# A change to a kernel

A Trainium2 kernel in raw Bass. Each change is traced through the code before it is run; then its result is given, and at the end why.

## The inputs

From the reference program:

~~~python
kernel_name = 'mk_vit_tower_d1_tok_img768_r4_be7ed4'
~~~

The reference program's inputs, by name, type and shape:

~~~text
x: float32 [64, 224, 224, 3]
L0_tok_W: float32 [768, 192]
L0_tok_b: float32 [192]
L0_attn_Wq: float32 [192, 192]
L0_attn_Wk: float32 [192, 192]
L0_attn_Wv: float32 [192, 192]
L0_attn_Wproj: float32 [192, 192]
L0_ffn_Wr: float32 [192, 8]
L0_ffn_w1: float32 [8, 192, 768]
L0_ffn_w3: float32 [8, 192, 768]
L0_ffn_w2: float32 [8, 768, 192]
L0_ffn_s1: float32 [192, 768]
L0_ffn_s3: float32 [192, 768]
L0_ffn_s2: float32 [768, 192]
~~~

## The kernel

This version passes the check below. Parts that the changes do not touch are left out, as marked.

~~~python
from contextlib import ExitStack
import numpy as np
import concourse.bass as bass
from concourse import mybir
ALU = mybir.AluOpType
ACT = mybir.ActivationFunctionType
AX = mybir.AxisListType
F32 = mybir.dt.float32
F16 = mybir.dt.float16
U32 = mybir.dt.uint32
I32 = mybir.dt.int32
B, GRID, PATCH = 64, 14, 16
S = GRID * GRID
N = B * S
D, NH, HD = 192, 12, 16
# ... lines 16 to 18 left out
UT = 4 * TP
UNITS = N // UT
PER = N // 128
E, INNER = 8, 768
MI = INNER // 128
CAP = -(-N * 2 * 5 // (E * 4))
SLOTS = E * CAP
EU = CAP // UT
KD = D // 2
# ... lines 28 to 30 left out
SCORE_SCALE = float(np.sqrt(2.0)) / 4.0
# ... lines 32 to 36 left out
assert CAP % UT == 0 and UNITS % 2 == 0
NEAR = 128
FAR = S - NEAR
HELD = 64
LAST = FAR - HELD
# ... lines 42 to 50 left out
class Tally:
    def __init__(self):
        self.base, self.n = 0, 0
    def step(self, ins, sem):
        self.n += 1
        ins.then_inc(sem, 1)
# ... lines 57 to 59 left out
    def enter(self, j, per):
        self.start, self.per = self.base + self.n, per
        self.base, self.n = self.start + j * per, 0
# ... lines 63 to 69 left out
TURNS = {
# ... lines 71 to 75 left out
    "last": PREV,
    "end": PREV,
}
KINDS = tuple(TURNS)
# ... lines 80 to 87 left out
XR = CAP // 8 - 3 * XT
XU = 3 * XT + XR
XUNITS = E * CAP // XU
SPARE = XU
def fills(kind, u, pos):
    def jobs(kind, before=99):
        return sum(1 for p in TURNS[kind] if p % NB == pos % NB and p < before)
    count = sum(jobs(k) for k in KINDS[:KINDS.index(kind)]) + jobs(kind, pos) + 1
    if kind == "mid":
        return count + (u - 1) * jobs("mid")
    return count + ((MIDS - 1) * jobs("mid") if KINDS.index(kind) > KINDS.index("mid") else 0)
# ... lines 99 to 102 left out
def parts_of(kind):
    return (kind in ("first", "mid", "late", "last"), kind in ("pro", "first", "mid", "late"),
            kind in ("mid", "late", "last", "end"), kind in ("pre", "pro", "first", "mid"))
# ... lines 106 to 113 left out
def closing_turns(turn):
    turn("mid", UNITS - 3, (UNITS - 4) // 2, 1)
    turn("late", UNITS - 2, (UNITS - 3) // 2, 0)
    turn("last", UNITS - 1, (UNITS - 2) // 2, 1)
# ... lines 118 to 149 left out
def attention(nc, dram):
    with ExitStack() as ctx:
        def sb(name, shape, dt=F32):
            return ctx.enter_context(nc.sbuf_tensor(name, shape, dt))
        def sem(name):
            return ctx.enter_context(nc.semaphore(name))
        def ps(name):
            return ctx.enter_context(nc.psum_tensor(name, [128, 512], F32))
# ... lines 158 to 175 left out
        qk = sb("qk", [128, 4, 2, NH * QW + HD], F16)
        qk_t = [sb(f"qk_t{s}", [128, NH * QKU + PAD], F16) for s in range(2)]
# ... lines 178 to 198 left out
        consts_in, zeroed, zero_set = sem("consts_in"), sem("zeroed"), sem("zero_set")
# ... lines 200 to 213 left out
        constants = ((w_tok, "w_tok"), (bias, "bias"), (w_qkv, "w_qkv"), (w_proj, "w_proj"),
                     (w_route, "w_route"), (rope, "rope"), (ident, "ident"), (causal, "causal"))
        @block.sync
        def _(sp):
            for s in range(2):
                sp.dma_start(patches[s][:, 0:KP * UT], dram["patches"][s * 128:(s + 1) * 128, :]).then_inc(patches_in[s], 16)
            for dst, src in constants:
                sp.dma_start(dst[:], dram[src]).then_inc(consts_in, 16)
# ... lines 222 to 276 left out
        def _(act):
# ... lines 278 to 282 left out
            def turn(kind, u, prior, slot):
# ... lines 284 to 295 left out
                for n in range(PAIRS):
# ... lines 297 to 313 left out
                    if n in (4, 5) and has_next:
# ... lines 315 to 318 left out
                        for t in range(2):
                            last = nc.scalar.copy(v[prev][:, 2 * (n - 4) + t, :, 0:HD],
                                                  bank[pos % NB][:, t * D:(t + 1) * D]
                                                  .rearrange("p (h d) -> p h d", h=NH))
                        last.then_inc(free[pos % NB], 1)
# ... lines 324 to 356 left out
        def _(dve):
            chain = Tally()
            def step(ins):
                chain.step(ins, vec)
            def settle():
                dve.wait_ge(vec, chain.value)
# ... lines 363 to 381 left out
            dve.wait_ge(consts_in, 16 * len(constants))
            tables = rope[:].rearrange("p (a c f) -> p a c f", a=2, c=2)
            def spread_of(which, src):
                settle()
                for t in range(4):
                    step(nc.vector.bn_stats(stats[:, which, t, :], src[:, t, :]))
                settle()
                dve.sem_inc(spacer, 1)
                for t in range(4):
                    step(nc.vector.bn_aggr(moments[:, which, t, :], stats[:, which, t, :]))
                settle()
                nc.vector.tensor_scalar(spread[:, which, :], moments[:, which, :, 1], EPS, None, ALU.add)\
                  .then_inc(spread_ready, 1)
            def norm(which, nth, src, dst, ready):
                dve.wait_ge(rstd_ready, nth)
                for t in range(4):
                    nc.vector.tensor_scalar(dst[:, t, :], src[:, t, :], moments[:, which, t, 0:1],
                                            rstd[:, which, t:t + 1], ALU.subtract, ALU.mult).then_inc(ready, 1)
            def multiply_x(u, n):
                dve.wait_ge(copied_out, PAIRS * u + n + 1)
                nc.vector.scalar_tensor_tensor(x_product[:, n % 2], x_pair[:, n % 4, 0], SCORE_SCALE / 2,
                                               x_pair[:, n % 4, 1], ALU.mult, ALU.mult).then_inc(multiplied_x, 1)
            def weigh(u, n):
                dve.wait_ge(crossed, PAIRS * u + n + 1)
                dve.wait_ge(inverted, PAIRS * u + n + 1)
                nc.vector.tensor_tensor(weights[:, n % 4], weights[:, n % 4], over(recip[:, n % 2], [128, 2, PACKED]),
                                        ALU.mult).then_inc(weighted, 1)
            def floor(u, n):
                dve.wait_ge(weighted, PAIRS * u + n + 1)
                masked = weights[:, n % 4, :, 0:MASKED]
                nc.vector.scalar_tensor_tensor(masked, masked, FLOOR, over(causal[:], [128, 2, MASKED]),
                                               ALU.max, ALU.mult).then_inc(floored, 1)
            def outputs(u, image):
                sums = y_sum[image][:, 0:2 * NH * VW].rearrange("p (h d) -> p h d", d=VW)
                dve.wait_ge(attended, PAIRS * u + PAIRS // 2 * (image + 1))
                step(nc.vector.tensor_scalar(den[:, 0, :], sums[:, :, HD], 1e-6, None, ALU.max))
                settle()
                step(nc.vector.reciprocal(den[:, 1, :], den[:, 0, :]))
                settle()
                out = y[:, 2 * image:2 * image + 2, :, :].rearrange("p t h d -> p (t h) d")
                nc.vector.tensor_tensor(out, sums[:, :, 0:HD], den[:, 1, :].unsqueeze(2).to_broadcast([128, 2 * NH, HD]),
                                        ALU.mult).then_inc(y_ready, 1)
            def turn(kind, u, prior, slot):
# ... lines 425 to 429 left out
                for n in range(PAIRS):
# ... lines 431 to 456 left out
                    if n in (3, 4) and has_next:
                        shape = [128, 2 * NH, 2, HD // 2]
                        for i in range(2):
# ... lines 460 to 464 left out
                            step(nc.vector.tensor_tensor(by_cos[i][:], src, over(tables[:, i, 0, :], shape), ALU.mult))
                            step(nc.vector.tensor_tensor(by_sin[i][:], src, over(tables[:, i, 1, :], shape), ALU.mult))
                        settle()
                        for i in range(2):
                            t = 2 * (n - 3) + i
                            step(nc.vector.tensor_tensor(rotated[:, t, :, 0:HD // 2], by_cos[i][:, :, 0, :],
                                                         by_sin[i][:, :, 1, :], ALU.subtract))
                            step(nc.vector.tensor_tensor(rotated[:, t, :, HD // 2:HD], by_cos[i][:, :, 1, :],
                                                         by_sin[i][:, :, 0, :], ALU.add))
# ... lines 474 to 483 left out
                    if n == 5 and has_prev:
                        out_of(PROJ)
                        dve.wait_ge(h_kept, u)
                        step(nc.vector.tensor_tensor(h2[prev][:], h2[prev][:], h[prev][:], ALU.add))
# ... lines 488 to 492 left out
                    if n == 11 and has_tokens:
                        dve.wait_ge(free[TOK[-1] % NB], fills(kind, u, TOK[-1]))
                        nc.vector.tensor_tensor(h_new[slot][:], h_new[slot][:], over(bias[:], [128, 4, D]), ALU.add)\
# ... lines 496 to 503 left out
            with dve.Fori(0, (MIDS - 1) // 2) as j:
                chain.enter(j, VECTOR_STEPS)
                turn("mid", 2 * j + 1, j, 1)
                turn("mid", 2 * j + 2, j, 0)
            chain.leave((MIDS - 1) // 2)
            closing_turns(turn)
        @block.gpsimd
        def _(pool):
            pool.wait_ge(presets, 22)
            pool.wait_ge(consts_in, 16 * len(constants))
# ... lines 514 to 517 left out
            def cross(u, n, opens):
# ... lines 519 to 522 left out
                nc.gpsimd.tensor_tensor(weights[:, n % 4], weights[:, n % 4], x_pair[:, n % 4, ::-1], ALU.mult)\
# ... lines 524 to 535 left out
        def _(pe):
            pe.wait_ge(consts_in, 16 * len(constants))
# ... lines 538 to 542 left out
            def turn(kind, u, prior, slot):
# ... lines 544 to 553 left out
                def transposed(jobs, src):
                    for k, pos in enumerate(jobs):
                        out = room(pos)
                        for t, (at, rows) in enumerate(zip(TILE_AT, TILE_ROWS)):
                            last = nc.tensor.transpose(out[0:KD, at:at + rows], src[0:rows, t, k * KD:(k + 1) * KD],
                                                       ident[0:rows, 0:rows])
                        last.then_inc(full[pos % NB], 1)
                def product(out, lhs, t, rhs, width):
                    for k in range(2):
                        last = nc.tensor.matmul(out, wide(lhs, k, t), rhs[:, k, 0:width], start=(k == 0), stop=(k == 1))
                    return last
                def tokens(n):
                    pos, at = TOK[n // 2], n % 2 * D
                    out = room(pos) if n % 2 == 0 else bank[pos % NB]
                    for i in range(KP):
                        last = nc.tensor.matmul(out[:, at:at + D], wide(patches[slot], i, n), tok_w[:, i, :],
                                                start=(i == 0), stop=(i == KP - 1))
                    if n % 2:
                        last.then_inc(full[pos % NB], 1)
                for n in range(PAIRS):
# ... lines 574 to 594 left out
                    if n in (4, 5) and has_next:
                        pos = VV[n - 4]
                        out = room(pos)
                        for c in range(2):
                            last = product(out[:, c * D:(c + 1) * D], normed_t, 2 * (n - 4) + c, qkv_w[:, :, 2 * D:3 * D], D)
                        last.then_inc(full[pos % NB], 1)
# ... lines 601 to 603 left out
                    if n == 5 and has_prev:
                        copied(YT)
                        for k, pos in enumerate(PROJ):
                            out = room(pos)
                            for c in range(2):
                                last = product(out[:, c * D:(c + 1) * D], y_t, 2 * k + c, proj_w, D)
                            last.then_inc(full[pos % NB], 1)
                    if n in (7, 8) and has_tokens:
                        if n == 7:
                            if kind == "mid":
                                pe.wait_ge(patches_in[slot], 16 * (prior + 3 - slot))
                            else:
                                pe.wait_ge(patches_in[slot], 16 * (u // 2 + 2))
                        tokens(n - 7)
                    if n == 9 and has_prev:
                        pe.wait_ge(x2_ready, 4 * u)
                        for pos, turn_part in zip(X2T, (turn_near, turn_far)):
                            out = room(pos)
                            for t, (at, rows) in enumerate(zip(TILE_AT, TILE_ROWS)):
                                last = turn_part(nc, out[:, at:at + rows], x2[prev][0:rows, t, :], ident[0:rows, 0:rows])
                            last.then_inc(full[pos % NB], 1)
                    if n == 11 and has_tokens:
                        tokens(2)
                        tokens(3)
                    if n == 11 and has_prev:
                        pos = X2T[0]
                        pe.wait_ge(free[pos % NB], fills(kind, u, pos))
                        out = room(ROUTE[0])[0:E, 0:UT]
                        nc.tensor.matmul(out, route_w[:, 0], x2_t[prev][:, 0:UT], start=True, stop=False)
                        last = nc.tensor.matmul(out, route_w[0:D - 128, 1], x2_t[prev][0:D - 128, UT:2 * UT],
                                                start=False, stop=True)
                        last.then_inc(full[ROUTE[0] % NB], 1)
            def scores(kind, u, n, qk_t):
                image, at = n // (PAIRS // 2), 2 * (n % (PAIRS // 2))
                if kind != "first" or n >= 2:
                    pe.wait_ge(copied_out, PAIRS * u + n - 1)
                first = image * QKS
                for part in range(3):
                    for c, head in enumerate((at, at + 1)):
                        p = QW * (head % 2)
                        out = score[n % 2][:, c, :]
                        q = qk_t[p:p + QR, head // 2 * QKU + first:]
                        k = qk_t[p:p + QR, (NH // 2 + head // 2) * QKU + first:]
                        if part == 0:
                            nc.tensor.matmul(out[:, LAST:PACKED], k[:, 0:NEAR], q[:, 0:S], start=True, stop=True)
                        elif part == 1:
                            nc.tensor.matmul(out[HELD:128, LAST:LAST + HELD], k[:, NEAR:NEAR + HELD],
                                             q[:, NEAR:NEAR + HELD], start=True, stop=True)
                        else:
                            last = nc.tensor.matmul(out[:, 0:LAST], k[:, NEAR:2 * NEAR], q[:, NEAR + HELD:S], start=True,
                                                    stop=True)
                last.then_inc(scored, 1)
            def attend(kind, u, n, v, held):
                image, at = n // (PAIRS // 2), 2 * (n % (PAIRS // 2))
                pe.wait_ge(floored, PAIRS * u + n + 1)
                if at == 0 and kind != "first":
                    pe.wait_ge(y_ready, 2 * u + image - 1)
                out = y_sum[image][:, 0:2 * NH * VW].rearrange("p (b h d) -> p b h d", b=2, d=VW)
                for c, head in enumerate((at, at + 1)):
                    w = weights[:, n % 4, c]
                    near, far = v[:, 2 * image, head, :], v[0:FAR, 2 * image + 1, head, :]
                    both = held[:, image, :, head * VW:(head + 1) * VW]
                    nc.tensor.matmul(out[0:HELD, :, head, :], w[:, LAST:LAST + HELD], both, start=True, stop=False)
                    nc.tensor.matmul(out[HELD:128, 0, head, :], w[:, LAST + HELD:MASKED], near, start=True, stop=True)
                    nc.tensor.matmul(out[0:HELD, 1, head, :], w[:, MASKED:MASKED + HELD], near, start=False, stop=True)
                    nc.tensor.matmul(out[HELD:FAR, 1, head, :], w[:, MASKED + HELD:PACKED], near, start=True, stop=False)
                    last = nc.tensor.matmul(out[HELD:FAR, 1, head, :], w[0:FAR, 0:LAST], far, start=False, stop=True)
                last.then_inc(attended, 1)
            turns(pe, turn)
def routing(nc, dram, slot_of, entry, T):
    ROUNDS, TRIALS, CHUNKS = 15, 3, 128 // E
    CUT = N // CHUNKS // 8
    with ExitStack() as ctx:
        def sb(name, shape, dt=F32):
            return ctx.enter_context(nc.sbuf_tensor(name, shape, dt))
        def sem(name):
            return ctx.enter_context(nc.semaphore(name))
        full3 = [128, E, PER]
        probs, first, second, keep, key, scratch, running, carry = (
            sb(n, full3) for n in ("probs", "first_choice", "second_choice", "keep", "key", "scratch", "running", "carry"))
# ... lines 684 to 696 stand in the diff
        enough = sb("enough", [128, TRIALS], I32)
        count = sb("count", [128, TRIALS])
        total = ctx.enter_context(nc.psum_tensor("total", [128, 512], F32))
        offset = ctx.enter_context(nc.psum_tensor("offset", [128, 2, 512], F32))
        (logits_in, bits_in, consts_in, entry_in, shifted, powered, vec, keyed, keys_out, keys_in, compared, totalled,
         settled, level_out, levels_in, enlarged, ranked, summed, spacer) = map(sem, (
             "logits_in", "bits_in", "route_consts_in", "entry_in", "shifted", "powered", "route_steps", "keyed", "keys_out",
             "keys_in", "compared", "totalled", "settled", "level_out", "levels_in", "enlarged", "ranked", "prefix_summed",
             "route_spacer"))
        block = ctx.enter_context(nc.Block())
        constants = ((rank, "rank"), (same, "same"), (before, "before"), (base, "base"))
        @block.sync
        def _(sp):
            sp.dma_start(probs[:], dram["logits"].rearrange("e (p t) -> p e t", p=128)).then_inc(logits_in, 16)
            for dst, src in constants:
                sp.dma_start(dst[:], dram[src]).then_inc(consts_in, 16)
            sp.dma_start(bits[:], dram["bits"]).then_inc(bits_in, 16)
            sp.dma_start(entry[:], dram["entry"]).then_inc(entry_in, 16)
            sp.wait_ge(keyed, 1)
            sp.dma_start(dram["keys"].rearrange("e (p t) -> p e t", p=128), key[:]).then_inc(keys_out, 16)
            sp.wait_ge(keys_out, 16)
            sp.dma_start(by_expert[:], dram["keys"].rearrange("e (c x) -> (e c) x", c=CHUNKS)).then_inc(keys_in, 16)
            load_weights(sp, dram, T, E)
            sp.wait_ge(settled, 1)
            sp.dma_start(dram["level"], level[:]).then_inc(level_out, 16)
            sp.wait_ge(level_out, 16)
            each = dram["level"].rearrange("(e c) x -> c e x", c=CHUNKS)[0:1]
            sp.dma_start(levels[:], each.to_broadcast([128, E, 2])).then_inc(levels_in, 16)
            sp.wait_ge(T.raw_in, 48)
        @block.scalar
        def _(act):
            act.wait_ge(shifted, 1)
            nc.scalar.activation(probs[:], probs[:], ACT.Exp).then_inc(powered, 1)
            act.wait_ge(T.raw_in, 48)
            weights_hi(nc, T, 0)
        @block.gpsimd
        def _(pool):
            n = 0
            pool.wait_ge(T.weights_hi, 3)
            for raw, hi, lo, last in lower_parts(T, 0):
                nc.gpsimd.tensor_scalar(raw, raw, WEIGHT_SCALE, None, ALU.mult).then_inc(enlarged, 1)
                pool.wait_ge(enlarged, n + 1)
                ins = nc.gpsimd.tensor_tensor(lo, raw, hi, ALU.subtract).then_inc(enlarged, 1)
                pool.wait_ge(enlarged, n + 2)
                n += 2
                if last:
# ... lines 743 to 760 stand in the diff
        @block.vector
        def _(dve):
            chain = Tally()
            def step(ins):
                chain.step(ins, vec)
                dve.wait_ge(vec, chain.value)
            def tt(out, a, b, op):
                step(nc.vector.tensor_tensor(out, a, b, op))
            def ts(out, a, s1, s2, op0, op1=None):
                step(nc.vector.tensor_scalar(out, a, s1, s2, op0, op1) if op1 is not None
                     else nc.vector.tensor_scalar(out, a, s1, None, op0))
            def per_token(x):
                return x[:].unsqueeze(1).to_broadcast(full3)
            def per_expert(x):
                return x.unsqueeze(2).to_broadcast(full3)
            def flat(x):
                return x[:].rearrange("p e t -> p (e t)")
            def fold(out, src, op):
                tt(scratch[:, 0:4], src[:, 0:4], src[:, 4:8], op)
                tt(scratch[:, 4:6], scratch[:, 0:2], scratch[:, 2:4], op)
                tt(out[:], scratch[:, 4], scratch[:, 5], op)
            def choose(out, top):
                fold(top, probs, ALU.max)
                tt(out[:], probs[:], per_token(top), ALU.is_equal)
                tt(out[:], out[:], per_expert(rank[:]), ALU.mult)
# ... lines 786 to 792 stand in the diff
            step(nc.vector.memset(carry[:], 1.0))
            step(nc.vector.memset(carry[:, :, 0], 0.0))
            step(nc.vector.memset(level[:], 0))
            dve.wait_ge(logits_in, 16)
            fold(top, probs, ALU.max)
            nc.vector.tensor_tensor(probs[:], probs[:], per_token(top), ALU.subtract).then_inc(shifted, 1)
            dve.wait_ge(powered, 1)
            fold(norm, probs, ALU.add)
            step(nc.vector.reciprocal(norm[:], norm[:]))
            tt(probs[:], probs[:], per_token(norm), ALU.mult)
            dve.wait_ge(consts_in, 16 * len(constants))
            choose(first, w1)
            step(nc.vector.scalar_tensor_tensor(probs[:], first[:], -2.0, probs[:], ALU.mult, ALU.add))
            choose(second, w2)
            tt(norm[:], w1[:], w2[:], ALU.add)
            ts(norm[:], norm[:], 1e-9, None, ALU.max)
            step(nc.vector.reciprocal(norm[:], norm[:]))
            tt(w1[:], w1[:], norm[:], ALU.mult)
            tt(w2[:], w2[:], norm[:], ALU.mult)
            tt(key[:], first[:], per_token(w1), ALU.mult)
            tt(scratch[:], second[:], per_token(w2), ALU.mult)
            tt(key[:], key[:], scratch[:], ALU.add)
            tt(scratch[:], first[:], second[:], ALU.add)
            nc.vector.scalar_tensor_tensor(key[:], scratch[:], -1.0, key[:], ALU.add, ALU.add).then_inc(keyed, 1)
            dve.wait_ge(entry_in, 16)
# ... lines 818 to 835 stand in the diff
                    if t < TRIALS - 1:
# ... lines 837 to 845 stand in the diff
            tt(scratch[:], key[:], per_expert(least), ALU.is_gt)
            tt(key[:], key[:], per_expert(least), ALU.is_equal)
            ranks(0, key)
            tt(place[:], room, offset[:, 0, 0:E], ALU.subtract)
            tt(running[:], running[:], per_expert(place[:]), ALU.is_le)
            tt(running[:], running[:], key[:], ALU.mult)
            tt(keep[:], running[:], scratch[:], ALU.add)
            ranks(1, keep)
            tt(place[:], base[:], offset[:, 1, 0:E], ALU.add)
            tt(running[:], running[:], per_expert(place[:]), ALU.add)
            tt(running[:], running[:], keep[:], ALU.mult)
            slots = slot_of[:].rearrange("p (t c) -> p t c", c=2)
            for c, choice in enumerate((first, second)):
                tt(choice[:], choice[:], running[:], ALU.mult)
                fold(best, choice, ALU.add)
                ts(slots[:, :, c], best[:], float(SLOTS), None, ALU.add)
TOKEN_SCALE, WEIGHT_SCALE, HIDDEN_SCALE = 2.0 ** 6, 2.0 ** 6, 2.0 ** 4
WHOLE = tuple((t * 128, 128) for t in range(ST // 128))
SHORT = tuple((t * 128, 128) for t in range(TAIL // 128))
ROUTED = tuple((t * XT, XT) for t in range(3)) + ((3 * XT, XR),)
assert TAIL == 256 and SHARED % 2 == 1 and XUNITS == 8 * E and ROUTED[-1][0] + XR == XU
def columns_of(tiles):
    return tiles[-1][0] + tiles[-1][1]
class FfnTensors:
    pass
def ffn_weights(ctx, nc):
    def sb(name, shape, dt=F32):
        return ctx.enter_context(nc.sbuf_tensor(f"ffn_{name}", shape, dt))
    T = FfnTensors()
    T.raw = [sb(f"raw{n}", [128, 2 * INNER]) for n in (1, 3)] + [sb("raw2", [128, MI * D])]
    T.w_hi = [[sb(f"w{n}_hi{s}", [128, 2 * INNER], F16) for n in (1, 3)] + [sb(f"w2_hi{s}", [128, MI * D], F16)]
              for s in range(2)]
    T.w_lo = [[sb(f"w{n}_lo{s}", [128, 2 * INNER], F16) for n in (1, 3)] + [sb(f"w2_lo{s}", [128, MI * D], F16)]
              for s in range(2)]
    T.raw_in, T.weights_hi, T.weights_lo = (
        ctx.enter_context(nc.semaphore(n)) for n in ("raw_in", "weights_hi", "weights_lo"))
    return T
def ffn_units(ctx, nc, T):
    def sb(name, shape, dt=F32):
        return ctx.enter_context(nc.sbuf_tensor(f"ffn_{name}", shape, dt))
    T.near_hi, T.near_lo, T.far, T.far_again = (
        [sb(f"tokens_{name}{s}", [128, ST], F16) for s in range(2)] for name in ("near_hi", "near_lo", "far", "far_again"))
    T.silu = sb("silu", [128, 2, ST])
    T.hidden = sb("hidden", [128, 2, ST])
    T.hidden_hi = [sb(f"hidden_hi{s}", [128, MI, ST], F16) for s in range(2)]
    T.hidden_lo = [sb(f"hidden_lo{s}", [128, MI, ST], F16) for s in range(2)]
    T.gate, T.up, T.out = (
        [ctx.enter_context(nc.psum_tensor(f"ffn_{name}{b}", [128, 512], F32)) for b in range(2)]
        for name in ("gate", "up", "out"))
    (T.gated, T.silued, T.multiplied, T.hi_ready, T.lo_ready, T.out_full, T.out_used, T.tokens_hi, T.tokens_lo) = (
        ctx.enter_context(nc.semaphore(n)) for n in (
            "gated", "silued", "multiplied", "hi_ready", "lo_ready", "out_full", "out_used", "tokens_hi", "tokens_lo"))
def load_weights(sp, dram, T, e):
    for dst, src in zip(T.raw, ("w1", "w3", "w2")):
        sp.dma_start(dst[:], dram[src][bass.ds(e * 128, 128), :]).then_inc(T.raw_in, 16)
def weights_hi(nc, T, ws):
    for raw, hi in zip(T.raw, T.w_hi[ws]):
        nc.scalar.activation(hi[:], raw[:], ACT.Copy, scale=WEIGHT_SCALE).then_inc(T.weights_hi, 1)
def lower_parts(T, ws):
    near, far, whole = slice(0, INNER), slice(INNER, 2 * INNER), slice(0, MI * D)
    for n, parts in enumerate(((near, far), (near, far), (whole,))):
        for part in parts:
            yield T.raw[n][:, part], T.w_hi[ws][n][:, part], T.w_lo[ws][n][:, part], part is parts[-1]
def weights_lo(nc, T, ws):
    for raw, hi, lo, last in lower_parts(T, ws):
        ins = nc.vector.scalar_tensor_tensor(lo, raw, WEIGHT_SCALE, hi, ALU.mult, ALU.subtract)
        if last:
            ins.then_inc(T.weights_lo, 1)
def tokens_hi(nc, T, slot, near, far, n):
    nc.scalar.activation(T.near_hi[slot][:, 0:n], near, ACT.Copy, scale=TOKEN_SCALE).then_inc(T.tokens_hi, 1)
    nc.scalar.activation(T.far_again[slot][D - 128:128, 0:n], far[D - 128:128], ACT.Copy, scale=TOKEN_SCALE)
    nc.scalar.activation(T.far[slot][:, 0:n], far, ACT.Copy, scale=TOKEN_SCALE).then_inc(T.tokens_hi, 1)
def tokens_lo(nc, dve, T, g, slot, near, far, n):
    dve.wait_ge(T.tokens_hi, 2 * g + 2)
    nc.vector.scalar_tensor_tensor(T.near_lo[slot][:, 0:n], near, TOKEN_SCALE, T.near_hi[slot][:, 0:n],
                                   ALU.mult, ALU.subtract).then_inc(T.tokens_lo, 1)
    low = T.far[slot][D - 128:128, 0:n]
    nc.vector.scalar_tensor_tensor(low, far, TOKEN_SCALE, low, ALU.mult, ALU.subtract).then_inc(T.tokens_lo, 1)
def tensor_pair(nc, pe, T, g, slot, ws, n, pair):
    if pair == 0:
# ... lines 926 to 944 left out
def tensor_out(nc, pe, T, g, slot, ws, tiles, third):
# ... lines 946 to 950 left out
    for k in range(third * share, (third + 1) * share):
# ... lines 952 to 960 left out
        last = nc.tensor.matmul(out, lo, w_hi[:, m, :], start=False, stop=(m == MI - 1))
        if m == MI - 1 and c == per - 1:
            last.then_inc(T.out_full, 1)
# ... lines 964 to 977 left out
def vector_unit(nc, dve, T, g, slot, n, split):
# ... lines 979 to 982 left out
    for m in range(MI):
        dve.wait_ge(T.silued, MI * g + m + 1)
        dve.wait_ge(T.lo_ready, MI * g + m + 1)
        nc.vector.scalar_tensor_tensor(T.hidden[:, m % 2, 0:n], T.up[m % 2][:, 0:n],
                                       HIDDEN_SCALE / (TOKEN_SCALE * WEIGHT_SCALE), T.silu[:, m % 2, 0:n],
                                       ALU.mult, ALU.mult).then_inc(T.multiplied, 1)
# ... lines 989 to 1011 left out
def closing(e, i, last):
    return isinstance(e, int) and e == E - 1 and i >= last
def ffn(nc, dram, T, slot_of, entry):
    with ExitStack() as ctx:
        def sb(name, shape, dt=F32):
            return ctx.enter_context(nc.sbuf_tensor(name, shape, dt))
        def sem(name):
            return ctx.enter_context(nc.semaphore(name))
# ... lines 1020 to 1027 left out
        turned = [ctx.enter_context(nc.psum_tensor(f"turned{k}", [128, 512], F32)) for k in range(2)]
# ... lines 1029 to 1074 left out
        def _(pool):
# ... lines 1076 to 1095 left out
            def scatter(v, i):
# ... lines 1097 to 1099 left out
                for t, (_, height) in enumerate(ROUTED):
                    nc.gpsimd.indirect_dma_start(
# ... lines 1102 to 1104 left out
                        compute_op=ALU.add).then_inc(scattered[slot], 16)
# ... lines 1106 to 1127 left out
        def _(pe):
            pe.wait_ge(ident_in, 16)
            def turn(v, half, slot):
                pe.wait_ge(rows_in[slot], 64 * half + 64)
                for t, (at, height) in enumerate(ROUTED):
# ... lines 1133 to 1135 left out
                    last = turn_far(nc, turned[1][:, at:at + height], src, eye)
                last.then_inc(turned_full, 1)
# ... lines 1138 to 1161 left out
        def _(act):
# ... lines 1163 to 1172 left out
            def put(v, half, uses, i, first):
# ... lines 1174 to 1178 left out
                for n in range(2):
                    act.wait_ge(T.out_full, 2 * g + n + 1)
                    for c, (_, height) in enumerate(ROUTED[2 * n:2 * n + 2]):
                        t = 2 * n + c
                        last = nc.scalar.activation(done[slot][0:height, t, :], T.out[n][0:height, c * D:(c + 1) * D],
                                                    ACT.Copy, scale=ids[i][0:height, t, 1:2].bitcast(F32))
                    last.then_inc(T.out_used, 1)
# ... lines 1186 to 1219 left out
        def _(dve):
# ... lines 1221 to 1229 left out
            def add(g, half, slot, tiles):
# ... lines 1231 to 1233 left out
                for n in range(2):
                    dve.wait_ge(T.out_full, 2 * g + n + 1)
                    nc.vector.scalar_tensor_tensor(
# ... lines 1237 to 1239 left out
                        ALU.mult, ALU.add).then_inc(T.out_used, 1)
            split_shared(0, 0, ST)
            def unit(g, half, slot, tiles):
# ... lines 1243 to 1250 left out
                if not (isinstance(g, int) and g == 0):
                    add(g - 1, half - (1 - slot), 1 - slot, WHOLE)
# ... lines 1253 to 1256 left out
            def routed(e, ws, v, half, i):
# ... lines 1258 to 1265 left out
                if opening(e, i):
                    add(g - 1, SHARED // 2, 0, SHORT)
# ... lines 1268 to 1282 left out
def causal_mask():
    last = np.arange(128)[:, None] <= HELD + np.arange(LAST)[None, :]
    near = np.arange(128)[:, None] <= np.arange(NEAR)[None, :]
    near[HELD:, 0:HELD] = near[0:HELD, 0:HELD]
    return np.concatenate([last, near], 1).astype(np.float32)
# ... lines 1288 to 1293 left out
def layout(x, L0_tok_W, L0_tok_b, L0_attn_Wq, L0_attn_Wk, L0_attn_Wv, L0_attn_Wproj, L0_ffn_Wr, L0_ffn_w1, L0_ffn_w3,
# ... lines 1295 to 1302 left out
    return {
# ... lines 1304 to 1313 left out
        "same": np.kron(np.eye(E, dtype=np.float32), np.ones((128 // E, 128 // E), np.float32)),
# ... lines 1315 to 1317 left out
        "base": np.tile(np.arange(E, dtype=np.float32) * CAP - SLOTS - 1, (128, 1)),
# ... lines 1319 to 1323 left out
def kernel(**inputs):
# ... lines 1325 to 1330 left out
    for n, shape, dt in (("h2", (N, D), F32), ("x2", (N + SPARE, D), F32), ("x2_t", (2 * 128, N), F32),
                         ("table", ((XUNITS + 2) * XU, 2), U32), ("logits", (E, N), F32), ("keys", (E, N), F32),
                         ("level", (128, 2), I32)):
# ... lines 1334 to 1338 left out
~~~

## The check

Each version is built for the chip and then run in the instruction-level simulator with its race detector on. The run must end, and the outputs must be finite and agree with the reference within bounds. A version can fail by a data race, a semaphore race, a deadlock, NaN or inf, wrong values, a read of memory that it has not written, or a refusal by the build. The simulator fills memory that was never written with NaN and refuses most reads of bytes that still belong to an earlier tile. The race detector takes semaphore waits and drains, with what follows from them, as order. Queue order serves between TensorE's matmuls and transposes, except in the row-tile case below; on another engine it does not order a compute instruction's write after an earlier compute instruction's read, whatever the distance. It also counts as data races, when nothing orders them, two engines on one PSUM bank and 32-partition quadrant, reads included; two matmuls from different row tiles of one tiling mode into one bank and quadrant; and two Pool instructions in which different Q7 cores both read or both write the same 16 partitions, the cores being counted from each operand's start partition. A wait on an engine's compute instruction covers its earlier compute instructions. Most reads of SBUF or PSUM bytes last written under another tensor's name are refused, padding included.

## Change 1, to the kernel above

~~~diff
--- before.py
+++ after.py
@@ -684,13 +684,12 @@
         top, norm, best, w1, w2 = (sb(n, [128, PER]) for n in ("top", "norm", "best", "w1", "w2"))
         before = sb("before", [128, 128])
         same = sb("same", [128, 128])
-        same16 = sb("same16", [128, 128], F16)
         rank = sb("rank", [128, E])
         base = sb("base", [128, E])
         place = sb("place", [128, E])
         bits = sb("bits", [128, ROUNDS * TRIALS], I32)
         by_expert = sb("by_expert", [128, 8 * CUT])
-        reached = sb("reached", [128, TRIALS, 8 * CUT], F16)
+        reached = sb("reached", [128, 8 * CUT], F16)
         level = sb("level", [128, 2], I32)
         levels = sb("levels", [128, E, 2], I32)
         trial = sb("trial", [128, TRIALS], I32)
@@ -743,18 +742,12 @@
                     pool.sem_inc(T.weights_lo, 1)
         @block.tensor
         def _(pe):
-            def total_of(t):
-                for c in range(8):
-                    last = nc.tensor.matmul(total[:, t * CUT:(t + 1) * CUT], same16[:],
-                                            reached[:, t, c * CUT:(c + 1) * CUT], start=(c == 0), stop=(c == 7))
-                last.then_inc(totalled, 1)
+            pe.wait_ge(consts_in, 16 * len(constants))
             with pe.Fori(0, ROUNDS) as i:
-                for t in range(TRIALS):
-                    pe.wait_ge(compared, TRIALS * i + t + 1)
-                    total_of(t)
+                pe.wait_ge(compared, TRIALS * i + TRIALS)
+                nc.tensor.matmul(total[:, 0:TRIALS], same[:], count[:], start=True, stop=True).then_inc(totalled, 1)
             pe.wait_ge(compared, TRIALS * ROUNDS + 1)
-            total_of(0)
-            pe.wait_ge(consts_in, 16 * len(constants))
+            nc.tensor.matmul(total[:, 0:TRIALS], same[:], count[:], start=True, stop=True).then_inc(totalled, 1)
             for n in range(2):
                 pe.wait_ge(ranked, n + 1)
                 nc.tensor.matmul(offset[:, n, 0:E], before[:], running[:, :, PER - 1], start=True, stop=True).then_inc(summed, 1)
@@ -786,7 +779,8 @@
                 fold(best, out, ALU.max)
                 tt(out[:], out[:], per_token(best), ALU.is_equal)
             def count_from(t, op, level):
-                nc.vector.tensor_scalar(reached[:, t], by_expert[:], level.bitcast(F32), None, op).then_inc(compared, 1)
+                nc.vector.tensor_scalar(reached[:], by_expert[:], level.bitcast(F32), None, op, ALU.add,
+                                        accum_out=count[:, t:t + 1]).then_inc(compared, 1)
             def ranks(n, src):
                 nc.vector.tensor_tensor_scan(flat(running), flat(carry), flat(src), 0.0, ALU.mult, ALU.add).then_inc(ranked, 1)
                 dve.wait_ge(summed, n + 1)
@@ -818,18 +812,15 @@
             shares = entry[:].bitcast(F32).rearrange("p (t c x) -> p t c x", c=2, x=2)
             for c, share in enumerate((w1, w2)):
                 ts(shares[:, :, c, 1], share[:], 1.0 / (HIDDEN_SCALE * WEIGHT_SCALE), None, ALU.mult)
-            step(nc.vector.tensor_copy(same16[:], same[:]))
             dve.wait_ge(bits_in, 16)
             dve.wait_ge(keys_in, 16)
             with dve.Fori(0, ROUNDS) as i:
-                chain.enter(i, 6)
+                chain.enter(i, 5)
                 tt(trial[:], level[:, 0:1].to_broadcast([128, TRIALS]), bits[:, bass.ds(i * TRIALS, TRIALS)], ALU.bitwise_or)
                 for t in range(TRIALS):
                     count_from(t, ALU.is_ge, trial[:, t:t + 1])
-                dve.wait_ge(totalled, TRIALS * i + TRIALS)
-                step(nc.vector.tensor_reduce(count[:], total[:, 0:TRIALS * CUT].rearrange("p (t x) -> p t x", t=TRIALS),
-                                             AX.X, ALU.add))
-                ts(enough[:], count[:], float(CAP), None, ALU.is_ge)
+                dve.wait_ge(totalled, i + 1)
+                ts(enough[:], total[:, 0:TRIALS], float(CAP), None, ALU.is_ge)
                 dve.sem_inc(spacer, 1)
                 for t in range(TRIALS):
                     step(nc.vector.copy_predicated(level[:, 0:1], enough[:, t:t + 1], trial[:, t:t + 1]))
@@ -837,9 +828,8 @@
                         dve.sem_inc(spacer, 1)
             chain.leave(ROUNDS)
             count_from(0, ALU.is_gt, level[:, 0:1])
-            dve.wait_ge(totalled, TRIALS * ROUNDS + 1)
-            step(nc.vector.tensor_reduce(count[:, 0:1], total[:, 0:CUT], AX.X, ALU.add))
-            nc.vector.tensor_scalar(level[:, 1:2].bitcast(F32), count[:, 0:1], -1.0, float(CAP), ALU.mult, ALU.add)\
+            dve.wait_ge(totalled, ROUNDS + 1)
+            nc.vector.tensor_scalar(level[:, 1:2].bitcast(F32), total[:, 0:1], -1.0, float(CAP), ALU.mult, ALU.add)\
               .then_inc(settled, 1)
             dve.wait_ge(levels_in, 16)
             least, room = levels[:, :, 0].bitcast(F32), levels[:, :, 1].bitcast(F32)
~~~

### Trace

1. The diff, hunk by hunk.
 - SBUF: `same16` goes. `reached` shrinks from [128, 3, 8*CUT] to [128, 8*CUT], F16.
 - PE: three groups of eight F16 matmuls per round become one fp32 matmul of `same[:]` with `count[:]` into `total[:, 0:3]`. `totalled` now rises once per round. The `consts_in` wait moves to the front, and the closing group becomes one matmul.
 - `count_from`: every t writes the same `reached[:]`, and the sum goes to `count[:, t:t+1]` through `accum_out`.
 - DVE: the `same16` copy before the loop and the `tensor_reduce` in the loop go. `chain.enter(i, 6)` becomes 5, the wait becomes `totalled, i + 1`, and `enough` reads `total` in PSUM.
 - Tail: the wait becomes `ROUNDS + 1`, the second reduce goes, and `level[:, 1:2]` is computed from `total[:, 0:1]`.

2. Sizes. N = 64*196 = 12544 and CHUNKS = 128/8 = 16, so each partition holds 784 keys. CUT = 784/8 = 98 and 8*CUT = 784, so `reached` matches `by_expert` [128, 784]. CAP = 125440/32 = 3920. SBUF use falls by 256 + 3136 bytes per partition, so no space sum is needed.

3. Chain count. The steps in one round are `tt(trial)` 1, `ts(enough)` 1, and three `copy_predicated`, total 5. The removed `tensor_reduce` was the sixth. `count_from` increments `compared`, not `vec`. Base 5*i is therefore right at i = 0, 7 and 14, and `chain.leave(ROUNDS)` continues from a matching base.

4. Semaphores by hand.
 - Round 0: DVE raises `compared` to 1, 2, 3. PE waits for 3 and raises `totalled` to 1, while DVE waits for 1.
 - Round 7: `compared` reaches 24 = 3*7+3, `totalled` reaches 8, and DVE waits for 8.
 - Round 14: 45, then 15.
 - Tail: `count_from(0, ...)` raises `compared` to 46, PE waits for 3*15+1 = 46, `totalled` becomes 16, and DVE waits for 16.
 Each semaphore has one incrementing engine, and nothing clears it here.

5. Could the early `consts_in` wait block? The four constant DMAs are issued by SP before `sp.wait_ge(keyed, 1)` and need nothing from PE. PE passes at 64. This wait also covers the new direct read of `same[:]` by PE and the later read of `before[:]`. The removed DVE copy had no wait of its own except through `step`, and nobody else reads `same16`.

6. `count` across engines. In round 0 columns 0, 1 and 2 are written by three DVE instructions before PE's wait for 3 passes, so no column is unwritten. Is a rewrite in round i+1 ordered after PE's read in round i? DVE waits for `totalled` >= i+1, and that increment is attached to the matmul that reads `count`. In the tail only column 0 is rewritten, again after `totalled` 15. Columns 1 and 2 still hold old finite numbers, and only `total[:, 0:1]` is used.

7. `total` across engines. PE writes it in round i and DVE reads it after `totalled` i+1. The next PE write needs `compared` 3(i+1)+3, whose increments come after `step` waited for the `ts(enough...)` read. PE and DVE are therefore never on that bank together. After the tail read of `total`, PE next writes `offset`, another tensor in another bank, so this too is separated. Each matmul has `start=True, stop=True`, so the old has-written bits do not matter.

8. `reached` within a round. Three DVE instructions write the same bytes with no wait between them: is this a race? Nobody reads `reached` any more: the PE matmuls that did are gone, and its only appearances are these writes. Hence no read-after-write and no write-after-read exists on it. What remains is write after write on one engine. The check denies queue order to a write after an earlier read outside TensorE; this pair contains no read. The Trainium skill's PSUM page describes the VectorE queue as strict FIFO, and its VectorE page describes a pipeline flush after each op, with stale reads as the measured failure. It does not say outright that two writes are ordered, so some risk stays. Across rounds, the `totalled` wait orders the pairs.

9. `trial` and `level`. `trial` is rewritten in round i+1 after `totalled` and after stepped copies, and earlier comparisons are covered by PE's wait on `compared`. The tail comparison reads `level[:, 0:1]` after the last stepped `copy_predicated`. `level[:, 1:2]` touches the other column, and SP reads both after `settled`.

10. Legality. `tensor_scalar` gets a [128, 1] fp32 view of `trial`, no second scalar, `ALU.add` as the accumulating op, and an fp32 SBUF `accum_out`. The F16 output holds only 0 or 1, and the sum goes to F32. Could the builder object to F16 here as low-precision accumulation? The accumulated output is F32, so the printed operands give no such case, though the builder's rule is not visible. The matmul is fp32 by fp32, K = 128, M = 128, N = 3, into one bank, like the existing fp32 `before` by `running` product. DVE reads of `total` take one PSUM input and write a 4-byte SBUF output.

11. Values. A per-partition count is at most 784, and `same` is a 0/1 block matrix over the 16 rows of an expert, so a total is at most 12544, exact in fp32. Formerly 98 partial columns were summed per trial, giving the same integer. `CAP - total` and the comparison with 3920 are unchanged. The accumulator starts afresh with each instruction if `accum_out` means this instruction's sum, the ordinary meaning.

12. Weighing. Counts, waits, chain base and shapes were all adjusted together. The riskiest new access is the repeated unwaited write of `reached[:]` in `nc.vector.tensor_scalar(reached[:], by_expert[:], ...)`. It is closed as far as the page allows by the absence of any reader and the in-order VectorE queue. Second is the form of `accum_out`. The forecast is a pass, with a data race on `reached` as the main alternative.

Verdict before the run: it passes the check (chance of passing: 72 in 100).

### Result

The version failed with a data race.

~~~text
RaceCondition: Single-core race (core 0)
WRITE(reached) without proper synchronization with prior op WRITE(reached) which is DVE instruction #3332, but this WRITE is only synchronized with DVE instructions through #3331.
Prior Instruction I-5642 : DVE TensorScalarPtr wait:S[route_steps]>=R[DVE_tmp_5639] out=[dt.float16@reached_set:[[784, 128], [1, 784]], dt.float32@count_set:[[3, 128], [1, 1]]] in=[dt.float32@by_expert_set:[[784, 128], [1, 784]], dt.float32@trial_set:[[3, 128], [1, 1]]] op0=AluOpType.is_ge reverse0=False op1=AluOpType.add reverse1=False apply_transpose=False is_tensor_scalar_addr=False is_scalar_tensor_tensor=False is_tensor_tensor_scan=False negate_second_output=False  update:S[compared]++1
Current Instruction I-5643 : DVE TensorScalarPtr out=[dt.float16@reached_set:[[784, 128], [1, 784]], dt.float32@count_set+1:[[3, 128], [1, 1]]] in=[dt.float32@by_expert_set:[[784, 128], [1, 784]], dt.float32@trial_set+1:[[3, 128], [1, 1]]] op0=AluOpType.is_ge reverse0=False op1=AluOpType.add reverse1=False apply_transpose=False is_tensor_scalar_addr=False is_scalar_tensor_tensor=False is_tensor_tensor_scan=False negate_second_output=False  update:S[compared]++1
~~~

## Why change 1 failed

Another version passed the same check. Against the failing version:

~~~diff
--- before.py
+++ after.py
@@ -689,7 +689,7 @@
         place = sb("place", [128, E])
         bits = sb("bits", [128, ROUNDS * TRIALS], I32)
         by_expert = sb("by_expert", [128, 8 * CUT])
-        reached = sb("reached", [128, 8 * CUT], F16)
+        reached = sb("reached", [128, TRIALS, 8 * CUT], F16)
         level = sb("level", [128, 2], I32)
         levels = sb("levels", [128, E, 2], I32)
         trial = sb("trial", [128, TRIALS], I32)
@@ -779,7 +779,7 @@
                 fold(best, out, ALU.max)
                 tt(out[:], out[:], per_token(best), ALU.is_equal)
             def count_from(t, op, level):
-                nc.vector.tensor_scalar(reached[:], by_expert[:], level.bitcast(F32), None, op, ALU.add,
+                nc.vector.tensor_scalar(reached[:, t], by_expert[:], level.bitcast(F32), None, op, ALU.add,
                                         accum_out=count[:, t:t + 1]).then_inc(compared, 1)
             def ranks(n, src):
                 nc.vector.tensor_tensor_scan(flat(running), flat(carry), flat(src), 0.0, ALU.mult, ALU.add).then_inc(ranked, 1)
~~~

The new `count_from` writes the whole of `reached[:]` for every `t`. Inside `for t in range(TRIALS)` nothing waits between the calls: each carries only `.then_inc(compared, 1)`, and DVE's next wait is `dve.wait_ge(totalled, i + 1)` after all three.

The message names the first pair. I-5642 writes `reached` and `count` column 0 and carries the wait on `route_steps`. I-5643 writes the same 784 F16 elements and `count_set+1` with no wait, so it is synchronized only through DVE #3331, while the earlier write is #3332. The t = 2 write has the same gap (not run).

The deciding rule is in the check's text: waits and drains are order, and between compute instructions queue order is granted only on TensorE, except in the row-tile case. The message shows it applied to two DVE writes.

The repair's `reached = sb("reached", [128, TRIALS, 8 * CUT], F16)` and `reached[:, t]` give each trial disjoint bytes. Rewrites in the next round, and the tail's write of slice 0, follow a `totalled` wait. That cures the reported overlap.

On a chip no value depends on the order: after the change nothing reads `reached`, and PE takes `count`, whose columns are disjoint. By the code only the checker objects.

The trace in hindsight. Step 8 found the exact pair and closed it wrongly. It argued that the check denies queue order to "a write after an earlier read" and that "this pair contains no read". That clause is one example; the positive rule is that waits and drains make order, with queue order serving TensorE. A write after a write to the same bytes on DVE therefore needs a wait or an explicit drain, reader or no reader. Strict FIFO issue on VectorE and the per-op pipeline flush were used as comfort, though neither is a semaphore wait or an explicit drain that the check counts. Step 12 then rested on "the absence of any reader", which bears on harm to values, not on the race verdict.

The printed code showed it: `reached[:]` has no `t` index, `count_from` bypasses `step`, and the removed declaration had a `TRIALS` dimension that kept the three writes apart.

The other counts hold on recount: five chain steps, `compared` 45 then 46, `totalled` 15 then 16, and 256 + 3136 bytes saved.

To carry over. When a change folds per-iteration slices of a VectorE output into one shared buffer, look for a wait or an explicit drain between successive writes even if the buffer is now a discard that nobody reads; this check reports a write after write to the same bytes on that engine with neither between them.
